# A change to a kernel

A Trainium2 kernel in raw Bass. Each change is traced through the code before it is run; then its result is given, and at the end why.

## The inputs

From the reference program:

~~~python
kernel_name = 'mk_gnn_preln_d2_gnn_r8_118a41'
~~~

The reference program's inputs, by name, type and shape:

~~~text
x: float32 [12500, 128]
src: int32 [200000]
dst: int32 [200000]
edge_attr_50: float32 [200000, 50]
L0_gnn_W_rel: float32 [128, 128]
L0_gnn_W_root: float32 [128, 128]
L0_gnn_b_rel: float32 [128]
L1_gnn_We1: float32 [50, 128]
L1_gnn_be1: float32 [128]
L1_gnn_We2: float32 [128, 128]
L1_gnn_be2: float32 [128]
L1_gnn_Wn1: float32 [128, 128]
L1_gnn_bn1: float32 [128]
L1_gnn_Wn2: float32 [128, 128]
L1_gnn_bn2: float32 [128]
~~~

## The kernel

This version passes the check below.

~~~python
from contextlib import ExitStack
import concourse.bass as bass
from concourse import mybir
F32 = mybir.dt.float32
I32 = mybir.dt.int32
ALU = mybir.AluOpType
ACT = mybir.ActivationFunctionType
AX = mybir.AxisListType
P = 128
N_NODES = 12500
N_EDGES = 200000
D = 128
D_EDGE = 50
EPS = 1e-5
TB = 4
BLOCK = TB * P
N_BLOCKS = -(-N_EDGES // BLOCK)
U = 17
ITERS = N_BLOCKS // U
assert ITERS * U == N_BLOCKS
GROUPS = -(-N_NODES // BLOCK)
N_PAD = GROUPS * BLOCK
BLOCKS_PAD = 512
BASE_MAX = N_PAD - P
HALF = 9
EF_BLOCKS = 3
EF_GROUPS = -(-U // EF_BLOCKS)
assert EF_GROUPS % 2 == 0
LATE = GROUPS - (ITERS - 1)
LATE_STEPS = -(-GROUPS // LATE)
assert LATE > 0 and BASE_MAX > N_NODES and LATE * LATE_STEPS - GROUPS < LATE
def build(nc, x, src_cols, dst_cols, dst_blocks, ef_blocks, w_rel_t, w_root_t, b_rel, we1, be1, we2, be2,
          wn1, bn1, wn2, bn2, out):
    h1_rows = nc.dram_tensor("h1_rows", (N_PAD, D), F32, kind="Internal").ap()
    y_rows = nc.dram_tensor("y_rows", (N_PAD, D), F32, kind="Internal").ap()
    lo_dram = nc.dram_tensor("lo_dram", (P, BLOCKS_PAD // P), I32, kind="Internal").ap()
    hi_dram = nc.dram_tensor("hi_dram", (P, BLOCKS_PAD // P), I32, kind="Internal").ap()
    def node_group(rows, g):
        return rows.rearrange("(g t p) f -> g p t f", t=TB, p=P)[bass.ds(g, 1)].rearrange("g p t f -> p (g t) f")
    with ExitStack() as ctx:
        def sb(name, shape, dt=F32):
            return ctx.enter_context(nc.sbuf_tensor(name, shape, dt))
        def bank(name):
            return ctx.enter_context(nc.psum_tensor(name, [P, TB * P], F32))
        def sem(name):
            return ctx.enter_context(nc.semaphore(name))
        agg = [sb("agg0", [P, N_PAD]), sb("agg1", [P, N_PAD])]
        rows = sb("rows", [P, U, TB, D])
        onehot = sb("onehot", [P, 2, TB, P])
        idx = sb("idx", [P, U * TB], I32)
        dst_sb = sb("dst_sb", [P, N_BLOCKS, TB], I32)
        dst_rel = sb("dst_rel", [P, N_BLOCKS, TB])
        blk_sb = agg[1][:, 0:BLOCKS_PAD // P * BLOCK].bitcast(I32).rearrange("p (c e) -> p c e", e=BLOCK)
        lo_sb = sb("lo_sb", [P, BLOCKS_PAD // P], I32)
        hi_sb = sb("hi_sb", [P, BLOCKS_PAD // P], I32)
        base_all = sb("base_all", [P, BLOCKS_PAD], I32)
        hi_row = sb("hi_row", [1, BLOCKS_PAD], I32)
        base_row = sb("base_row", [1, BLOCKS_PAD], I32)
        diff_row = sb("diff_row", [1, BLOCKS_PAD], I32)
        due_row = sb("due_row", [1, N_BLOCKS], I32)
        span = sb("span", [1, 2], I32)
        plan = sb("plan", [1, 2], I32)
        iota_i = sb("iota_i", [P, P], I32)
        part_i = sb("part_i", [P, 1], I32)
        iota_f = sb("iota_f", [P, P])
        part_f = sb("part_f", [P, 1])
        ident = sb("ident", [P, P])
        eps = sb("eps", [P, 1])
        w_rel_sb, w_root_sb = sb("w_rel_sb", [D, D]), sb("w_root_sb", [D, D])
        we1_sb, we2_sb = sb("we1_sb", [D_EDGE, D]), sb("we2_sb", [D, D])
        wn1_sb, wn2_sb = sb("wn1_sb", [D, D]), sb("wn2_sb", [D, D])
        be1_col, bn1_col = sb("be1_col", [D, 1]), sb("bn1_col", [D, 1])
        b_rel_all, be2_all, bn2_all = sb("b_rel_all", [P, D]), sb("be2_all", [P, D]), sb("bn2_all", [P, D])
        e_stats, e_mv = sb("e_stats", [P, U, TB, 6]), sb("e_mv", [P, U, TB, 2])
        e_std, e_rstd, e_shift = sb("e_std", [P, U, TB]), sb("e_rstd", [P, U, TB]), sb("e_shift", [P, U, TB])
        n_stats, n_mv = sb("n_stats", [P, LATE, TB, 6]), sb("n_mv", [P, LATE, TB, 2])
        n_std, n_rstd = sb("n_std", [P, LATE, TB]), sb("n_rstd", [P, LATE, TB])
        n_shift = sb("n_shift", [P, LATE, TB])
        xs, ys = sb("xs", [P, LATE, TB, D]), sb("ys", [P, LATE, TB, D])
        def node_sets(name, k):
            return [sb(name, [P, TB, D])[:, :, :]] + [rows[:, (LATE - 1) * k + r, :, :] for r in range(LATE - 1)]
        def flat(sets):
            return [s.rearrange("p t f -> p (t f)") for s in sets]
        hs, h1s = node_sets("hs", 0), node_sets("h1s", 1)
        hT, aggT = flat(node_sets("hT", 2)), flat(node_sets("aggT", 3))
        ef = [sb("ef_a", [D_EDGE, EF_BLOCKS, BLOCK]), sb("ef_b", [D_EDGE, EF_BLOCKS, BLOCK])]
        hidden = sb("hidden", [P, 2, BLOCK])
        iota_ps = bank("iota_ps")
        seg = [bank("seg_a"), bank("seg_b")]
        hid_ps, ew_ps = bank("hid_ps"), bank("ew_ps")
        node_t, node_o = [bank("node_t"), hid_ps, ew_ps], [bank("node_o"), *seg]
        assert LATE <= 3
        s_idx_a, s_idx_b = sem("s_idx_a"), sem("s_idx_b")
        s_dst, s_blk, s_lo_out, s_hi_out = sem("s_dst"), sem("s_blk"), sem("s_lo_out"), sem("s_hi_out")
        s_lohi, s_lohi_back = sem("s_lohi"), sem("s_lohi_back")
        s_wts = sem("s_wts")
        s_iota, s_const, s_setup, s_plan = sem("s_iota"), sem("s_const"), sem("s_setup"), sem("s_plan")
        s_ident, s_pass = sem("s_ident"), sem("s_pass")
        s_rows = [[sem(f"s_rows{l}_{u}") for u in range(U)] for l in range(2)]
        s_seg = [sem("s_seg_done0"), sem("s_seg_done1")]
        s_acc = [sem("s_acc_done0"), sem("s_acc_done1")]
        s_onehot = [sem("s_onehot0"), sem("s_onehot1")]
        s_bn, s_recip, s_add = sem("s_bn"), sem("s_recip"), sem("s_add")
        s_stats, s_std, s_shift, s_h = sem("s_stats"), sem("s_std"), sem("s_shift"), sem("s_h")
        s_ef = [sem("s_ef_a"), sem("s_ef_b")]
        s_hid, s_silu, s_ew, s_msg = sem("s_hid_done"), sem("s_silu"), sem("s_ew_done"), sem("s_msg")
        s_nx, s_nh, s_nhT, s_nT, s_nbias = sem("s_nx"), sem("s_nh"), sem("s_nhT"), sem("s_nT"), sem("s_nbias")
        s_nx1 = sem("s_nx1")
        s_nbn, s_nstats = [sem("s_nbn0"), sem("s_nbn1")], [sem("s_nstats0"), sem("s_nstats1")]
        s_nstd, s_nrecip = [sem("s_nstd0"), sem("s_nstd1")], [sem("s_nrecip0"), sem("s_nrecip1")]
        s_nshift = [sem("s_nshift0"), sem("s_nshift1")]
        s_no, s_nh1, s_ny, s_h1_out, s_y_out = sem("s_no"), sem("s_nh1"), sem("s_ny"), sem("s_h1_out"), sem("s_y_out")
        s_my, s_mhid, s_msilu, s_mo, s_mbias = sem("s_my"), sem("s_mhid"), sem("s_msilu"), sem("s_mo"), sem("s_mbias")
        s_mout, s_out = sem("s_mout"), sem("s_out")
        block = ctx.enter_context(nc.Block())
        N_WTS = 11
        def done(i, u):
            return i * U + (U + u + 1)
        def slot_free(i, u, slots):
            if u >= slots:
                return done(i, u - slots)
            return done(i, max(v for v in range(U) if v % slots == u % slots) - U)
        def hold(eng, s, value):
            eng.wait_ge(s, value)
            eng.nop(nofuse=True)
        def load_plan(eng):
            eng.wait_ge(s_plan, 1)
            passes = eng.value_load(plan[0:1, 0:1], min_val=1, max_val=-(-N_PAD // P) + 1)
            n_late = eng.value_load(plan[0:1, 1:2], min_val=1, max_val=LATE_STEPS)
            return passes, n_late
        def loop_group(it):
            return (it + (GROUPS - 1)) % GROUPS
        def late_groups(j):
            return [(j * LATE + (GROUPS - LATE + r)) % GROUPS for r in range(LATE)]
        def side_by_side(updates):
            for u in sorted(updates[0]):
                for steps in updates:
                    steps[u]()
        def updates(passes, n_late):
            return passes * ITERS + n_late * LATE
        @block.sync
        def _(sp):
            def load_idx(it, first, last, s):
                sp.dma_start(idx[:, first * TB:last * TB],
                             src_cols[:, bass.ds(it * (U * TB) + first * TB, (last - first) * TB)]).then_inc(s, 16)
            load_idx(0, 0, HALF, s_idx_a)
            load_idx(0, HALF, U, s_idx_b)
            sp.dma_start(blk_sb[:, :, :], dst_blocks.rearrange("p (c e) -> p c e", e=BLOCK)).then_inc(s_blk, 16)
            sp.dma_start(dst_sb[:, :, :], dst_cols.rearrange("p (k t) -> p k t", t=TB)).then_inc(s_dst, 16)
            sp.wait_ge(s_lohi, 2)
            sp.dma_start(lo_dram, lo_sb[:, :]).then_inc(s_lo_out, 16)
            sp.dma_start(hi_dram, hi_sb[:, :]).then_inc(s_hi_out, 16)
            lo_row = lo_dram.rearrange("p c -> (p c)").rearrange("(a k) -> a k", a=1)
            sp.wait_ge(s_lo_out, 16)
            sp.dma_start(base_row[:, :], lo_row).then_inc(s_lohi_back, 16)
            sp.dma_start(base_all[:, :], lo_row.to_broadcast([P, BLOCKS_PAD])).then_inc(s_lohi_back, 16)
            sp.wait_ge(s_hi_out, 16)
            sp.dma_start(hi_row[:, :], hi_dram.rearrange("p c -> (p c)").rearrange("(a k) -> a k", a=1)
                         ).then_inc(s_lohi_back, 16)
            for dst, w in ((w_rel_sb, w_rel_t), (w_root_sb, w_root_t), (we1_sb, we1), (we2_sb, we2),
                           (wn1_sb, wn1), (wn2_sb, wn2), (be1_col, be1), (bn1_col, bn1)):
                sp.dma_start(dst[:, :], w).then_inc(s_wts, 16)
            for dst, b in ((b_rel_all, b_rel), (be2_all, be2), (bn2_all, bn2)):
                sp.dma_start(dst[:, :], b.to_broadcast([P, D])).then_inc(s_wts, 16)
            passes, n_late = load_plan(sp)
            def node_x(groups, n):
                hold(sp, s_ny, n + 1)
                for r, g in enumerate(groups):
                    sp.dma_start(xs[:, r, :, :], node_group(x, g)).then_inc(s_nx, 16)
            with sp.Fori(0, passes) as p:
                with sp.Fori(0, ITERS) as it:
                    i = p * ITERS + it
                    node_x([loop_group(it)], i)
                    for u in range(HALF):
                        hold(sp, s_rows[0][u], i * (16 * TB) + 16 * TB)
                    load_idx(it + 1, 0, HALF, s_idx_a)
                    for u in range(HALF, U):
                        hold(sp, s_rows[0][u], i * (16 * TB) + 16 * TB)
                    load_idx(it + 1, HALF, U, s_idx_b)
            with sp.Fori(0, n_late) as j:
                node_x(late_groups(j), passes * ITERS + j * LATE)
            hold(sp, s_y_out, updates(passes, n_late) * 16)
            def node_y(groups, n):
                hold(sp, s_mout, n + 1)
                for r, g in enumerate(groups):
                    sp.dma_start(ys[:, r, :, :], node_group(y_rows, g)).then_inc(s_my, 16)
            with sp.Fori(0, passes) as p:
                with sp.Fori(0, ITERS) as it:
                    i = p * ITERS + it
                    node_y([loop_group(it)], i)
                    for u in range(HALF):
                        hold(sp, s_rows[1][u], i * (16 * TB) + 16 * TB)
                    load_idx(it + 1, 0, HALF, s_idx_a)
                    for u in range(HALF, U):
                        hold(sp, s_rows[1][u], i * (16 * TB) + 16 * TB)
                    load_idx(it + 1, HALF, U, s_idx_b)
            with sp.Fori(0, n_late) as j:
                node_y(late_groups(j), passes * ITERS + j * LATE)
        @block.gpsimd
        def _(pool):
            nc.gpsimd.iota(iota_i[:, :], pattern=[[1, P]], base=0, channel_multiplier=0)
            nc.gpsimd.iota(part_i[:, :], pattern=[[0, 1]], base=0, channel_multiplier=1)
            nc.gpsimd.iota(due_row[:, :], pattern=[[BLOCK, ITERS], [0, U]], base=0,
                           channel_multiplier=0).then_inc(s_iota, 1)
            passes_so_far = pool.alloc_register("passes_so_far")
            pool.reg_mov(passes_so_far, 1)
            def gather(layer, table, i, loads_before):
                for u in range(U):
                    if u == 0:
                        hold(pool, s_idx_a, (loads_before + i) * 16 + 16)
                    if u == HALF:
                        hold(pool, s_idx_b, (loads_before + i) * 16 + 16)
                    hold(pool, s_seg[layer], slot_free(i, u, U))
                    for t in range(TB):
                        j = u * TB + t
                        pool.indirect_dma_start(
                            out=rows[:, u, t, :], out_offset=None, in_=table,
                            in_offset=bass.IndirectOffsetOnAxis(ap=idx[:, j:j + 1], axis=0),
                        ).then_inc(s_rows[layer][u], 16)
            with pool.Fori(0, passes_so_far) as p:
                with pool.Fori(0, ITERS) as it:
                    gather(0, x, p * ITERS + it, 0)
                hold(pool, s_plan, 1)
                pool.reg_load(passes_so_far, plan[0:1, 0:1])
            passes, n_late = load_plan(pool)
            hold(pool, s_h1_out, updates(passes, n_late) * 16)
            hold(pool, s_ny, updates(passes, n_late) + 1)
            with pool.Fori(0, passes) as p:
                with pool.Fori(0, ITERS) as it:
                    gather(1, h1_rows, p * ITERS + it, passes * ITERS)
        @block.tensor
        def _(pe):
            pe.sem_inc(s_seg[0], U)
            pe.sem_inc(s_seg[1], U)
            pe.sem_inc(s_hid, U)
            pe.sem_inc(s_ew, U)
            passes, n_late = load_plan(pe)
            pe.wait_ge(s_wts, 16 * N_WTS)
            pe.wait_ge(s_ident, 1)
            def segment_sum(layer, i, u):
                pe.wait_ge(s_acc[layer], slot_free(i, u, 2))
                for t in range(TB):
                    mm = pe.matmul(seg[u % 2][:, 0:P], rows[:, u, t, :], onehot[:, u % 2, t, :],
                                   start=(t == 0), stop=(t == TB - 1))
                mm.then_inc(s_seg[layer], 1)
            def node_update0(n, r):
                def transpose():
                    pe.wait_ge(s_nh, n + 1)
                    for t in range(TB):
                        tr = pe.transpose(node_t[r][:, t * P:(t + 1) * P], hs[r][:, t, :], ident[:, :])
                    tr.then_inc(s_nhT, 1)
                def product():
                    pe.wait_ge(s_nT, n + 1)
                    for t in range(TB):
                        o = node_o[r][:, t * D:(t + 1) * D]
                        pe.matmul(o, hT[r][:, t * P:(t + 1) * P], w_root_sb[:, :], start=True, stop=False)
                        mm = pe.matmul(o, aggT[r][:, t * P:(t + 1) * P], w_rel_sb[:, :], start=False, stop=True)
                    mm.then_inc(s_no, 1)
                return {7: transpose, 9: product}
            with pe.Fori(0, passes) as p:
                with pe.Fori(0, ITERS) as it:
                    i = p * ITERS + it
                    steps = node_update0(i, 0)
                    for u in range(U):
                        if u in steps:
                            steps[u]()
                        pe.wait_ge(s_onehot[0], i * U + u + 1)
                        pe.wait_ge(s_h, i * U + u + 1)
                        segment_sum(0, i, u)
            hold(pe, s_acc[0], done(passes * ITERS, -1))
            with pe.Fori(0, n_late) as j:
                side_by_side([node_update0(passes * ITERS + j * LATE + r, r) for r in range(LATE)])
            def edge_hidden(i, u):
                g, k = u // EF_BLOCKS, u % EF_BLOCKS
                if k == 0:
                    pe.wait_ge(s_ef[g % 2], i * (8 * EF_GROUPS) + 16 * (g // 2 + 1))
                pe.matmul(hid_ps[:, :], we1_sb[:, :], ef[g % 2][:, k, :], start=True, stop=True).then_inc(s_hid, 1)
            def edge_weights(i, u):
                pe.wait_ge(s_silu, i * U + u + 1)
                for t in range(TB):
                    mm = pe.matmul(ew_ps[:, t * D:(t + 1) * D], hidden[:, u % 2, t * P:(t + 1) * P], we2_sb[:, :],
                                   start=True, stop=True)
                mm.then_inc(s_ew, 1)
            HIDDEN_AT = 2
            def node_update1(g, n, r, acc_done):
                def hidden_layer():
                    hold(pe, s_acc[1], acc_done)
                    pe.matmul(node_t[r][:, :], wn1_sb[:, :], agg[1][:, bass.ds(g * BLOCK, BLOCK)],
                              start=True, stop=True).then_inc(s_mhid, 1)
                def product():
                    pe.wait_ge(s_msilu, n + 1)
                    for t in range(TB):
                        mm = pe.matmul(node_o[r][:, t * D:(t + 1) * D], hT[r][:, t * P:(t + 1) * P], wn2_sb[:, :],
                                       start=True, stop=True)
                    mm.then_inc(s_mo, 1)
                return {HIDDEN_AT: hidden_layer, 5: product}
            with pe.Fori(0, passes) as p:
                with pe.Fori(0, ITERS) as it:
                    i = p * ITERS + it
                    steps = node_update1(loop_group(it), i, 0, done(i, HIDDEN_AT - 1))
                    edge_hidden(i, 0)
                    for u in range(U):
                        edge_weights(i, u)
                        if u + 1 < U:
                            edge_hidden(i, u + 1)
                        if u in steps:
                            steps[u]()
                        pe.wait_ge(s_msg, i * U + u + 1)
                        segment_sum(1, i, u)
            with pe.Fori(0, n_late) as j:
                side_by_side([node_update1(g, passes * ITERS + j * LATE + r, r, done(passes * ITERS, -1))
                              for r, g in enumerate(late_groups(j))])
        @block.scalar
        def _(act):
            passes, n_late = load_plan(act)
            act.wait_ge(s_const, 1)
            act.wait_ge(s_wts, 16 * N_WTS)
            def edge_std(i, u):
                act.wait_ge(s_stats, i * U + u + 1)
                nc.scalar.activation(e_std[:, u, :], e_mv[:, u, :, 1], ACT.Sqrt, bias=eps[:, :]).then_inc(s_std, 1)
            def edge_relu(i, u):
                act.wait_ge(s_shift, i * U + u + 1)
                for t in range(TB):
                    op = nc.scalar.activation(rows[:, u, t, :], rows[:, u, t, :], ACT.Relu,
                                              bias=e_shift[:, u, t:t + 1], scale=e_rstd[:, u, t:t + 1])
                op.then_inc(s_h, 1)
            def node_std(n, r, ln):
                act.wait_ge(s_nstats[ln], n + 1)
                nc.scalar.activation(n_std[:, r, :], n_mv[:, r, :, 1], ACT.Sqrt, bias=eps[:, :]).then_inc(s_nstd[ln], 1)
            def node_relu(dst, n, r, ln):
                act.wait_ge(s_nshift[ln], n + 1)
                for t in range(TB):
                    op = nc.scalar.activation(dst[:, t, :], xs[:, r, t, :], ACT.Relu,
                                              bias=n_shift[:, r, t:t + 1], scale=n_rstd[:, r, t:t + 1])
                op.then_inc((s_nh, s_nh1)[ln], 1)
            TURN_AT = 8
            def node_update0(g, n, r, acc_done, issued):
                def turned():
                    act.wait_ge(s_nhT, n + 1)
                    nc.scalar.activation(hT[r], node_t[r][:, :], ACT.Copy)
                    act.wait_ge(s_acc[0], acc_done)
                    nc.scalar.activation(aggT[r], agg[0][:, bass.ds(g * BLOCK, BLOCK)],
                                         ACT.Copy).then_inc(s_nT, 1)
                def h1():
                    node_relu(h1s[r], n, r, 1)
                    act.wait_ge(s_nh1, n + 1)
                    act.dma_start(node_group(h1_rows, g), h1s[r]).then_inc(s_h1_out, 16)
                def y():
                    act.wait_ge(s_ny, n + 2)
                    act.dma_start(node_group(y_rows, g), ys[:, r, :, :]).then_inc(s_y_out, 16)
                def stored():
                    act.wait_ge(s_h1_out, issued * 16)
                    act.wait_ge(s_y_out, issued * 16)
                return {4: lambda: node_std(n, r, 0), 6: lambda: node_relu(hs[r], n, r, 0), TURN_AT: turned,
                        11: lambda: node_std(n, r, 1), 13: h1, 15: y, 16: stored}
            with act.Fori(0, passes) as p:
                with act.Fori(0, ITERS) as it:
                    i = p * ITERS + it
                    steps = node_update0(loop_group(it), i, 0, done(i, TURN_AT - 1), i + 1)
                    edge_std(i, 0)
                    for u in range(U):
                        if u in steps:
                            steps[u]()
                        edge_relu(i, u)
                        if u + 1 < U:
                            edge_std(i, u + 1)
            hold(act, s_seg[0], done(passes * ITERS, -1))
            with act.Fori(0, n_late) as j:
                n = passes * ITERS + j * LATE
                side_by_side([node_update0(g, n + r, r, done(passes * ITERS, -1), n + LATE)
                              for r, g in enumerate(late_groups(j))])
            def node_update1(g, n, r, issued):
                def hidden_layer():
                    act.wait_ge(s_mhid, n + 1)
                    nc.scalar.activation(hT[r], node_t[r][:, :], ACT.Silu, bias=bn1_col[:, :]).then_inc(s_msilu, 1)
                def result():
                    act.wait_ge(s_mout, n + 2)
                    act.dma_start(node_group(out, g), xs[:, r, :, :]).then_inc(s_out, 16)
                def stored():
                    act.wait_ge(s_out, issued * 16)
                return {3: hidden_layer, 9: result, 14: stored}
            def load_ef(it, g):
                first, last = g * EF_BLOCKS, min((g + 1) * EF_BLOCKS, U)
                act.dma_start(ef[g % 2][:, 0:last - first, :],
                              ef_blocks[bass.ds(it * U + first, last - first)].rearrange("k c e -> c k e")
                              ).then_inc(s_ef[g % 2], 16)
            load_ef(0, 0)
            load_ef(0, 1)
            with act.Fori(0, passes) as p:
                with act.Fori(0, ITERS) as it:
                    i = p * ITERS + it
                    steps = node_update1(loop_group(it), i, 0, i + 1)
                    for u in range(U):
                        act.wait_ge(s_hid, done(i, u))
                        act.wait_ge(s_ew, slot_free(i, u, 2))
                        nc.scalar.activation(hidden[:, u % 2, :], hid_ps[:, :], ACT.Silu,
                                             bias=be1_col[:, :]).then_inc(s_silu, 1)
                        g = u // EF_BLOCKS
                        if u == min((g + 1) * EF_BLOCKS, U) - 1:
                            load_ef(it + (g + 2) // EF_GROUPS, (g + 2) % EF_GROUPS)
                        if u in steps:
                            steps[u]()
            for g in range(2):
                hold(act, s_ef[g], passes * (8 * EF_GROUPS * ITERS) + 16)
            with act.Fori(0, n_late) as j:
                n = passes * ITERS + j * LATE
                side_by_side([node_update1(g, n + r, r, n + LATE) for r, g in enumerate(late_groups(j))])
        @block.vector
        def _(dve):
            v = nc.vector
            dve.sem_inc(s_acc[0], U)
            dve.sem_inc(s_acc[1], U)
            dve.sem_inc(s_ny, 1)
            dve.sem_inc(s_mout, 1)
            v.memset(eps[:, :], EPS).then_inc(s_const, 1)
            dve.wait_ge(s_iota, 1)
            v.tensor_copy(iota_ps[:, 0:P], iota_i[:, :])
            v.tensor_copy(iota_f[:, :], iota_i[:, :])
            v.tensor_copy(part_f[:, :], part_i[:, :]).then_inc(s_setup, 1)
            dve.wait_ge(s_setup, 1)
            v.tensor_scalar(ident[:, :], iota_f[:, :], part_f[:, 0:1], None, ALU.is_equal).then_inc(s_ident, 1)
            dve.wait_ge(s_blk, 16)
            v.tensor_reduce(lo_sb[:, :], blk_sb[:, :, :], AX.X, ALU.min).then_inc(s_lohi, 1)
            v.tensor_reduce(hi_sb[:, :], blk_sb[:, :, :], AX.X, ALU.max).then_inc(s_lohi, 1)
            v.memset(agg[0][:, :], 0.0)
            dve.wait_ge(s_lohi_back, 48)
            v.tensor_tensor(diff_row[:, :], hi_row[:, :], base_row[:, :], ALU.subtract).then_inc(s_setup, 1)
            dve.wait_ge(s_setup, 2)
            v.tensor_reduce(span[:, 0:1], diff_row[:, :], AX.X, ALU.max).then_inc(s_setup, 1)
            dve.wait_ge(s_setup, 3)
            v.tensor_tensor(diff_row[:, 0:N_BLOCKS], base_row[:, 0:N_BLOCKS], due_row[:, :],
                            ALU.subtract).then_inc(s_setup, 1)
            v.tensor_scalar(plan[:, 0:1], span[:, 0:1], 7, None, ALU.arith_shift_right).then_inc(s_setup, 1)
            dve.wait_ge(s_setup, 5)
            v.tensor_reduce(span[:, 1:2], diff_row[:, 0:N_BLOCKS], AX.X, ALU.min).then_inc(s_setup, 1)
            dve.wait_ge(s_setup, 6)
            v.tensor_scalar(plan[:, 0:1], plan[:, 0:1], 1.0, None, ALU.add).then_inc(s_setup, 1)
            v.tensor_scalar(span[:, 1:2], span[:, 1:2], 0.0, 1.0 - LATE_STEPS, ALU.is_ge, ALU.mult).then_inc(s_setup, 1)
            dve.wait_ge(s_setup, 8)
            v.tensor_scalar(plan[:, 1:2], span[:, 1:2], float(LATE_STEPS), None, ALU.add).then_inc(s_plan, 1)
            passes, n_late = load_plan(dve)
            dve.wait_ge(s_dst, 16)
            def window_targets():
                return v.tensor_tensor(dst_rel[:, :, :], dst_sb[:, :, :],
                                       base_all[:, 0:N_BLOCKS].unsqueeze(2).to_broadcast([P, N_BLOCKS, TB]),
                                       ALU.subtract)
            def next_pass(n):
                v.tensor_scalar(dst_rel[:, :, :], dst_rel[:, :, :], float(P), None, ALU.subtract)
                v.tensor_scalar(base_row[:, :], base_row[:, :], float(P), float(BASE_MAX), ALU.add,
                                ALU.min).then_inc(s_pass, 1)
                dve.wait_ge(s_pass, n)
            def one_hot(layer, i, it, u):
                dve.wait_ge(s_seg[layer], slot_free(i, u, 2))
                v.tensor_tensor(onehot[:, u % 2, :, :],
                                iota_ps[:, 0:P].unsqueeze(1).to_broadcast([P, TB, P]),
                                dst_rel[:, bass.ds(it * U + u, 1), :].rearrange("p k t -> p (k t)").unsqueeze(2)
                                .to_broadcast([P, TB, P]),
                                ALU.is_equal).then_inc(s_onehot[layer], 1)
            def add_window(layer, i, it, u):
                base = dve.value_load(base_row[0:1, bass.ds(it * U + u, 1)], min_val=0, max_val=BASE_MAX)
                window = agg[layer][:, bass.ds(base, P)]
                dve.wait_ge(s_seg[layer], done(i, u))
                dve.wait_ge(s_acc[layer], done(i, u - 1))
                v.tensor_tensor(window, seg[u % 2][:, 0:P], window, ALU.add).then_inc(s_acc[layer], 1)
            def edge_stats(i, u):
                dve.wait_ge(s_rows[0][u], i * (16 * TB) + 16 * TB)
                for t in range(TB):
                    op = v.bn_stats(e_stats[:, u, t, :], rows[:, u, t, :])
                op.then_inc(s_bn, 1)
                hold(dve, s_bn, i * U + u + 1)
                for t in range(TB):
                    op = v.bn_aggr(e_mv[:, u, t, :], e_stats[:, u, t, :])
                op.then_inc(s_stats, 1)
            def edge_shift(i, u):
                dve.wait_ge(s_std, i * U + u + 1)
                v.reciprocal(e_rstd[:, u, :], e_std[:, u, :]).then_inc(s_recip, 1)
                dve.wait_ge(s_recip, i * U + u + 1)
                v.scalar_tensor_tensor(e_shift[:, u, :], e_mv[:, u, :, 0], -1.0, e_rstd[:, u, :],
                                       ALU.mult, ALU.mult).then_inc(s_shift, 1)
            def node_stats(n, r, ln):
                for t in range(TB):
                    op = v.bn_stats(n_stats[:, r, t, :], xs[:, r, t, :])
                op.then_inc(s_nbn[ln], 1)
                hold(dve, s_nbn[ln], n + 1)
                for t in range(TB):
                    op = v.bn_aggr(n_mv[:, r, t, :], n_stats[:, r, t, :])
                op.then_inc(s_nstats[ln], 1)
            def node_shift(n, r, ln):
                dve.wait_ge(s_nstd[ln], n + 1)
                v.reciprocal(n_rstd[:, r, :], n_std[:, r, :]).then_inc(s_nrecip[ln], 1)
                dve.wait_ge(s_nrecip[ln], n + 1)
                v.scalar_tensor_tensor(n_shift[:, r, :], n_mv[:, r, :, 0], -1.0, n_rstd[:, r, :],
                                       ALU.mult, ALU.mult).then_inc(s_nshift[ln], 1)
            def node_update0(n, r, loaded):
                def stats_x():
                    dve.wait_ge(s_nx, loaded * 16)
                    node_stats(n, r, 0)
                def x1():
                    dve.wait_ge(s_no, n + 1)
                    o = node_o[r][:, :].rearrange("p (t f) -> p t f", t=TB)
                    v.tensor_tensor(o, o, b_rel_all[:, :].unsqueeze(1).to_broadcast([P, TB, D]),
                                    ALU.add).then_inc(s_nbias, 1)
                    dve.wait_ge(s_nbias, n + 1)
                    v.tensor_tensor(xs[:, r, :, :], o, xs[:, r, :, :], ALU.add).then_inc(s_nx1, 1)
                    dve.wait_ge(s_nx1, n + 1)
                    node_stats(n, r, 1)
                def y():
                    dve.wait_ge(s_nh1, n + 1)
                    v.tensor_tensor(ys[:, r, :, :], xs[:, r, :, :], h1s[r], ALU.add).then_inc(s_ny, 1)
                return {2: stats_x, 4: lambda: node_shift(n, r, 0), 9: x1, 11: lambda: node_shift(n, r, 1), 13: y}
            window_targets().then_inc(s_setup, 1)
            dve.wait_ge(s_setup, 9)
            with dve.Fori(0, passes) as p:
                with dve.Fori(0, ITERS) as it:
                    i = p * ITERS + it
                    steps = node_update0(i, 0, i + 1)
                    edge_stats(i, 0)
                    edge_stats(i, 1)
                    edge_shift(i, 0)
                    for u in range(U):
                        one_hot(0, i, it, u)
                        if u + 2 < U:
                            edge_stats(i, u + 2)
                        if u + 1 < U:
                            edge_shift(i, u + 1)
                        add_window(0, i, it, u)
                        if u in steps:
                            steps[u]()
                next_pass(p + 1)
            with dve.Fori(0, n_late) as j:
                n = passes * ITERS + j * LATE
                side_by_side([node_update0(n + r, r, n + LATE) for r in range(LATE)])
            v.memset(agg[1][:, :], 0.0)
            window_targets()
            v.tensor_copy(base_row[:, :], base_all[0:1, :]).then_inc(s_setup, 1)
            dve.wait_ge(s_setup, 10)
            def message(i, u):
                dve.wait_ge(s_ew, done(i, u))
                ew = ew_ps[:, :].rearrange("p (t f) -> p t f", t=TB)
                v.tensor_tensor(ew, ew, be2_all[:, :].unsqueeze(1).to_broadcast([P, TB, D]),
                                ALU.add).then_inc(s_add, 1)
                dve.wait_ge(s_add, i * U + u + 1)
                dve.wait_ge(s_rows[1][u], i * (16 * TB) + 16 * TB)
                v.tensor_tensor(rows[:, u, :, :], ew, rows[:, u, :, :], ALU.mult).then_inc(s_msg, 1)
            def node_update1(n, r, loaded):
                def result():
                    dve.wait_ge(s_mo, n + 1)
                    o = node_o[r][:, :].rearrange("p (t f) -> p t f", t=TB)
                    v.tensor_tensor(o, o, bn2_all[:, :].unsqueeze(1).to_broadcast([P, TB, D]),
                                    ALU.add).then_inc(s_mbias, 1)
                    dve.wait_ge(s_mbias, n + 1)
                    dve.wait_ge(s_my, loaded * 16)
                    v.tensor_tensor(xs[:, r, :, :], o, ys[:, r, :, :], ALU.add).then_inc(s_mout, 1)
                return {8: result}
            with dve.Fori(0, passes) as p:
                with dve.Fori(0, ITERS) as it:
                    i = p * ITERS + it
                    steps = node_update1(i, 0, i + 1)
                    for u in range(U):
                        one_hot(1, i, it, u)
                        message(i, u)
                        add_window(1, i, it, u)
                        if u in steps:
                            steps[u]()
                next_pass(passes + p + 1)
            with dve.Fori(0, n_late) as j:
                n = passes * ITERS + j * LATE
                side_by_side([node_update1(n + r, r, n + LATE) for r in range(LATE)])
def kernel(x, src, dst, edge_attr_50, L0_gnn_W_rel, L0_gnn_W_root, L0_gnn_b_rel, L1_gnn_We1, L1_gnn_be1,
           L1_gnn_We2, L1_gnn_be2, L1_gnn_Wn1, L1_gnn_bn1, L1_gnn_Wn2, L1_gnn_bn2):
    import numpy as np
    import concourse.bacc as bacc
    from concourse.bass_utils import run_bass_kernel_spmd as run
    edges_pad = N_BLOCKS * BLOCK
    x_pad = np.zeros((N_PAD, D), np.float32)
    x_pad[:N_NODES] = x
    src_pad = np.zeros(edges_pad, np.int32)
    src_pad[:N_EDGES] = src
    dst_pad = np.full(BLOCKS_PAD * BLOCK, N_NODES, np.int32)
    dst_pad[:N_EDGES] = dst
    ef_pad = np.zeros((edges_pad, D_EDGE), np.float32)
    ef_pad[:N_EDGES] = edge_attr_50
    src_cols = src_pad.reshape(-1, P).T
    ef_cols = ef_pad.reshape(N_BLOCKS, BLOCK, D_EDGE).transpose(0, 2, 1)
    arrays = {
        "x": x_pad,
        "src_cols": np.concatenate([src_cols, src_cols[:, :U * TB]], axis=1),
        "dst_cols": dst_pad[:edges_pad].reshape(-1, P).T,
        "dst_blocks": dst_pad.reshape(P, -1),
        "ef_blocks": np.concatenate([ef_cols, ef_cols[:2 * EF_BLOCKS]]),
        "w_rel_t": np.asarray(L0_gnn_W_rel).T, "w_root_t": np.asarray(L0_gnn_W_root).T,
        "b_rel": np.asarray(L0_gnn_b_rel)[None, :],
        "we1": L1_gnn_We1, "be1": np.asarray(L1_gnn_be1)[:, None],
        "we2": L1_gnn_We2, "be2": np.asarray(L1_gnn_be2)[None, :],
        "wn1": L1_gnn_Wn1, "bn1": np.asarray(L1_gnn_bn1)[:, None],
        "wn2": L1_gnn_Wn2, "bn2": np.asarray(L1_gnn_bn2)[None, :],
    }
    arrays = {name: np.ascontiguousarray(a) for name, a in arrays.items()}
    nc = bacc.Bacc("TRN2", target_bir_lowering=False, num_devices=1)
    args = [nc.dram_tensor(name, a.shape, mybir.dt.from_np(a.dtype), kind="ExternalInput").ap()
            for name, a in arrays.items()]
    out = nc.dram_tensor("out", (N_PAD, D), F32, kind="ExternalOutput").ap()
    build(nc, *args, out)
    got = run(nc, [arrays], core_ids=[0])
    return got.results[0]["out"][:N_NODES]
~~~

## The check

Each version is built for the chip and then run in the instruction-level simulator with its race detector on. The run must end, and the outputs must be finite and agree with the reference within bounds. A version can fail by a data race, a semaphore race, a deadlock, NaN or inf, wrong values, a read of memory that it has not written, or a refusal by the build. The simulator fills memory that was never written with NaN and refuses most reads of bytes that still belong to an earlier tile.

## Change 1, to the kernel above

~~~diff
--- before.py
+++ after.py
@@ -24,6 +24,7 @@
 BASE_MAX = N_PAD - P
 HALF = 9
 EF_BLOCKS = 3
+HOT = 3
 EF_GROUPS = -(-U // EF_BLOCKS)
 assert EF_GROUPS % 2 == 0
 LATE = GROUPS - (ITERS - 1)
@@ -46,7 +47,7 @@
             return ctx.enter_context(nc.semaphore(name))
         agg = [sb("agg0", [P, N_PAD]), sb("agg1", [P, N_PAD])]
         rows = sb("rows", [P, U, TB, D])
-        onehot = sb("onehot", [P, 2, TB, P])
+        onehot = sb("onehot", [P, HOT, TB, P])
         idx = sb("idx", [P, U * TB], I32)
         dst_sb = sb("dst_sb", [P, N_BLOCKS, TB], I32)
         dst_rel = sb("dst_rel", [P, N_BLOCKS, TB])
@@ -54,7 +55,7 @@
         lo_sb = sb("lo_sb", [P, BLOCKS_PAD // P], I32)
         hi_sb = sb("hi_sb", [P, BLOCKS_PAD // P], I32)
         base_all = sb("base_all", [P, BLOCKS_PAD], I32)
-        hi_row = sb("hi_row", [1, BLOCKS_PAD], I32)
+        hi_row = agg[1][0:1, BLOCKS_PAD // P * BLOCK:BLOCKS_PAD // P * BLOCK + BLOCKS_PAD].bitcast(I32)
         base_row = sb("base_row", [1, BLOCKS_PAD], I32)
         diff_row = sb("diff_row", [1, BLOCKS_PAD], I32)
         due_row = sb("due_row", [1, N_BLOCKS], I32)
@@ -87,8 +88,9 @@
         hidden = sb("hidden", [P, 2, BLOCK])
         iota_ps = bank("iota_ps")
         seg = [bank("seg_a"), bank("seg_b")]
-        hid_ps, ew_ps = bank("hid_ps"), bank("ew_ps")
-        node_t, node_o = [bank("node_t"), hid_ps, ew_ps], [bank("node_o"), *seg]
+        hid_ps, ew_ps = [bank("hid_a"), bank("hid_b")], [bank("ew_a"), bank("ew_b")]
+        node = bank("node")
+        node_t, node_o = [node, hid_ps[0], ew_ps[0]], [node, *seg]
         assert LATE <= 3
         s_idx_a, s_idx_b = sem("s_idx_a"), sem("s_idx_b")
         s_dst, s_blk, s_lo_out, s_hi_out = sem("s_dst"), sem("s_blk"), sem("s_lo_out"), sem("s_hi_out")
@@ -232,15 +234,12 @@
         def _(pe):
             pe.sem_inc(s_seg[0], U)
             pe.sem_inc(s_seg[1], U)
-            pe.sem_inc(s_hid, U)
-            pe.sem_inc(s_ew, U)
             passes, n_late = load_plan(pe)
             pe.wait_ge(s_wts, 16 * N_WTS)
             pe.wait_ge(s_ident, 1)
-            def segment_sum(layer, i, u):
-                pe.wait_ge(s_acc[layer], slot_free(i, u, 2))
-                for t in range(TB):
-                    mm = pe.matmul(seg[u % 2][:, 0:P], rows[:, u, t, :], onehot[:, u % 2, t, :],
+            def segment_sum(layer, u):
+                for t in range(TB):
+                    mm = pe.matmul(seg[u % 2][:, 0:P], rows[:, u, t, :], onehot[:, u % HOT, t, :],
                                    start=(t == 0), stop=(t == TB - 1))
                 mm.then_inc(s_seg[layer], 1)
             def node_update0(n, r):
@@ -266,7 +265,8 @@
                             steps[u]()
                         pe.wait_ge(s_onehot[0], i * U + u + 1)
                         pe.wait_ge(s_h, i * U + u + 1)
-                        segment_sum(0, i, u)
+                        pe.wait_ge(s_acc[0], slot_free(i, u, 2))
+                        segment_sum(0, u)
             hold(pe, s_acc[0], done(passes * ITERS, -1))
             with pe.Fori(0, n_late) as j:
                 side_by_side([node_update0(passes * ITERS + j * LATE + r, r) for r in range(LATE)])
@@ -274,16 +274,18 @@
                 g, k = u // EF_BLOCKS, u % EF_BLOCKS
                 if k == 0:
                     pe.wait_ge(s_ef[g % 2], i * (8 * EF_GROUPS) + 16 * (g // 2 + 1))
-                pe.matmul(hid_ps[:, :], we1_sb[:, :], ef[g % 2][:, k, :], start=True, stop=True).then_inc(s_hid, 1)
+                pe.matmul(hid_ps[u % 2][:, :], we1_sb[:, :], ef[g % 2][:, k, :], start=True, stop=True
+                          ).then_inc(s_hid, 1)
             def edge_weights(i, u):
-                pe.wait_ge(s_silu, i * U + u + 1)
-                for t in range(TB):
-                    mm = pe.matmul(ew_ps[:, t * D:(t + 1) * D], hidden[:, u % 2, t * P:(t + 1) * P], we2_sb[:, :],
-                                   start=True, stop=True)
+                pe.wait_ge(s_silu, i * U + (u + 1))
+                for t in range(TB):
+                    mm = pe.matmul(ew_ps[u % 2][:, t * D:(t + 1) * D], hidden[:, u % 2, t * P:(t + 1) * P],
+                                   we2_sb[:, :], start=True, stop=True)
                 mm.then_inc(s_ew, 1)
             HIDDEN_AT = 2
             def node_update1(g, n, r, acc_done):
                 def hidden_layer():
+                    pe.wait_ge(s_mout, n + 1)
                     hold(pe, s_acc[1], acc_done)
                     pe.matmul(node_t[r][:, :], wn1_sb[:, :], agg[1][:, bass.ds(g * BLOCK, BLOCK)],
                               start=True, stop=True).then_inc(s_mhid, 1)
@@ -294,19 +296,28 @@
                                        start=True, stop=True)
                     mm.then_inc(s_mo, 1)
                 return {HIDDEN_AT: hidden_layer, 5: product}
+            edge_hidden(0, 0)
+            edge_hidden(0, 1)
+            edge_weights(0, 0)
             with pe.Fori(0, passes) as p:
                 with pe.Fori(0, ITERS) as it:
                     i = p * ITERS + it
                     steps = node_update1(loop_group(it), i, 0, done(i, HIDDEN_AT - 1))
-                    edge_hidden(i, 0)
                     for u in range(U):
-                        edge_weights(i, u)
-                        if u + 1 < U:
-                            edge_hidden(i, u + 1)
                         if u in steps:
                             steps[u]()
-                        pe.wait_ge(s_msg, i * U + u + 1)
-                        segment_sum(1, i, u)
+                        if u + 2 < U:
+                            edge_hidden(i, u + 2)
+                            edge_weights(i, u + 1)
+                        elif u + 1 < U:
+                            edge_weights(i, u + 1)
+                            edge_hidden(i + 1, u + 2 - U)
+                        else:
+                            edge_hidden(i + 1, u + 2 - U)
+                        pe.wait_ge(s_msg, i * U + (u + 1))
+                        segment_sum(1, u)
+                        if u + 1 == U:
+                            edge_weights(i + 1, 0)
             with pe.Fori(0, n_late) as j:
                 side_by_side([node_update1(g, passes * ITERS + j * LATE + r, r, done(passes * ITERS, -1))
                               for r, g in enumerate(late_groups(j))])
@@ -386,15 +397,16 @@
                               ).then_inc(s_ef[g % 2], 16)
             load_ef(0, 0)
             load_ef(0, 1)
+            def edge_silu(i, u):
+                act.wait_ge(s_hid, i * U + (u + 1))
+                nc.scalar.activation(hidden[:, u % 2, :], hid_ps[u % 2][:, :], ACT.Silu,
+                                     bias=be1_col[:, :]).then_inc(s_silu, 1)
             with act.Fori(0, passes) as p:
                 with act.Fori(0, ITERS) as it:
                     i = p * ITERS + it
                     steps = node_update1(loop_group(it), i, 0, i + 1)
                     for u in range(U):
-                        act.wait_ge(s_hid, done(i, u))
-                        act.wait_ge(s_ew, slot_free(i, u, 2))
-                        nc.scalar.activation(hidden[:, u % 2, :], hid_ps[:, :], ACT.Silu,
-                                             bias=be1_col[:, :]).then_inc(s_silu, 1)
+                        edge_silu(i, u)
                         g = u // EF_BLOCKS
                         if u == min((g + 1) * EF_BLOCKS, U) - 1:
                             load_ef(it + (g + 2) // EF_GROUPS, (g + 2) % EF_GROUPS)
@@ -402,6 +414,9 @@
                             steps[u]()
             for g in range(2):
                 hold(act, s_ef[g], passes * (8 * EF_GROUPS * ITERS) + 16)
+            edge_silu(passes * ITERS, 0)
+            edge_silu(passes * ITERS, 1)
+            hold(act, s_ew, passes * ITERS * U + 1)
             with act.Fori(0, n_late) as j:
                 n = passes * ITERS + j * LATE
                 side_by_side([node_update1(g, n + r, r, n + LATE) for r, g in enumerate(late_groups(j))])
@@ -449,9 +464,8 @@
                 v.tensor_scalar(base_row[:, :], base_row[:, :], float(P), float(BASE_MAX), ALU.add,
                                 ALU.min).then_inc(s_pass, 1)
                 dve.wait_ge(s_pass, n)
-            def one_hot(layer, i, it, u):
-                dve.wait_ge(s_seg[layer], slot_free(i, u, 2))
-                v.tensor_tensor(onehot[:, u % 2, :, :],
+            def one_hot(layer, it, u):
+                v.tensor_tensor(onehot[:, u % HOT, :, :],
                                 iota_ps[:, 0:P].unsqueeze(1).to_broadcast([P, TB, P]),
                                 dst_rel[:, bass.ds(it * U + u, 1), :].rearrange("p k t -> p (k t)").unsqueeze(2)
                                 .to_broadcast([P, TB, P]),
@@ -518,7 +532,8 @@
                     edge_stats(i, 1)
                     edge_shift(i, 0)
                     for u in range(U):
-                        one_hot(0, i, it, u)
+                        dve.wait_ge(s_seg[0], slot_free(i, u, HOT))
+                        one_hot(0, it, u)
                         if u + 2 < U:
                             edge_stats(i, u + 2)
                         if u + 1 < U:
@@ -534,13 +549,15 @@
             window_targets()
             v.tensor_copy(base_row[:, :], base_all[0:1, :]).then_inc(s_setup, 1)
             dve.wait_ge(s_setup, 10)
-            def message(i, u):
-                dve.wait_ge(s_ew, done(i, u))
-                ew = ew_ps[:, :].rearrange("p (t f) -> p t f", t=TB)
+            def edge_bias(i, u):
+                dve.wait_ge(s_ew, i * U + (u + 1))
+                ew = ew_ps[u % 2][:, :].rearrange("p (t f) -> p t f", t=TB)
                 v.tensor_tensor(ew, ew, be2_all[:, :].unsqueeze(1).to_broadcast([P, TB, D]),
                                 ALU.add).then_inc(s_add, 1)
-                dve.wait_ge(s_add, i * U + u + 1)
+            def message(i, u):
+                dve.wait_ge(s_add, i * U + (u + 1))
                 dve.wait_ge(s_rows[1][u], i * (16 * TB) + 16 * TB)
+                ew = ew_ps[u % 2][:, :].rearrange("p (t f) -> p t f", t=TB)
                 v.tensor_tensor(rows[:, u, :, :], ew, rows[:, u, :, :], ALU.mult).then_inc(s_msg, 1)
             def node_update1(n, r, loaded):
                 def result():
@@ -556,10 +573,18 @@
                 with dve.Fori(0, ITERS) as it:
                     i = p * ITERS + it
                     steps = node_update1(i, 0, i + 1)
+                    edge_bias(i, 0)
+                    one_hot(1, it, 0)
                     for u in range(U):
-                        one_hot(1, i, it, u)
                         message(i, u)
-                        add_window(1, i, it, u)
+                        if u + 1 < U:
+                            one_hot(1, it, u + 1)
+                        if u > 0:
+                            add_window(1, i, it, u - 1)
+                        if u + 1 < U:
+                            edge_bias(i, u + 1)
+                        else:
+                            add_window(1, i, it, u)
                         if u in steps:
                             steps[u]()
                 next_pass(passes + p + 1)
~~~

### Trace

1. Hunks in order.
   - `HOT = 3` is new, and `onehot` grows from two slots to three.
   - `hi_row` becomes an int32 view of `agg[1]`, partition 0, columns 2048 to 2559.
   - `hid_ps` and `ew_ps` become two banks each, and one bank `node` serves as both `node_t[0]` and `node_o[0]`.
   - The `sem_inc`s of `s_hid` and `s_ew` by U go, ACT's `s_hid` wait and DVE's `s_ew` wait change to `i * U + (u + 1)`, and ACT's `s_ew` wait before each silu goes.
   - `segment_sum` loses its `s_acc` wait, which stays only in layer 0. `one_hot` loses its `s_seg` wait in the same way.
   - `edge_hidden` and `edge_weights` pick banks by `u % 2`.
   - PE `node_update1.hidden_layer` gains `pe.wait_ge(s_mout, n + 1)`.
   - The layer 1 PE loop is pipelined ahead, with a prologue and wrap-around work.
   - ACT gets `edge_silu`, two extra calls after the loop, and a hold on `s_ew`.
   - DVE splits `message` into `edge_bias` and `message`, and delays `add_window` by one block.

2. Constants: N_BLOCKS = 391, U = 17, ITERS = 23, GROUPS = 25, N_PAD = 12800, LATE = 3, LATE_STEPS = 9.

3. Space. `onehot` adds 2048 bytes per partition and the removed `hi_row` frees 2048, so the SBUF total is unchanged. PSUM holds iota, seg ×2, hid ×2, ew ×2 and node. That is 8 banks of 2 KiB, exactly the 8 the Trainium skill gives in its PSUM page.

4. Does `hi_row` collide with `blk_sb`? `blk_sb` takes columns 0 to 2047 and `hi_row` starts at 2048. It is written by the DMA counted in `s_lohi_back`, and `dve.wait_ge(s_lohi_back, 48)` precedes its read. The memset of `agg[1]` comes after layer 0 on DVE, well past `dve.wait_ge(s_setup, 2)`. This is clean.

5. Layer 0 with the shared `node` bank. `transpose` writes it and ACT copies it to `hT`, then increments `s_nT` on the following activation. `product` waits for `s_nT >= n + 1` before writing the bank. DVE reads it in `x1` and waits on `s_nx1`. The next transpose needs `s_nh`, which needs a later `s_nshift[0]` that DVE issues after that wait. The order holds.

6. Layer 0 one-hots: `slot_free(i, u, 3)` for u = 0, 1, 2 gives the previous trip's blocks 15, 16, 14, the last users of slots 0, 1, 2. For u = 5 it gives block 2. Correct.

7. Layer 1 hidden banks.
   - Block u+2 overwrites `hid_ps[u % 2]` at trip u. PE already passed `s_silu` for block u inside `edge_weights(i, u)`.
   - U is odd, so block 16 and the next block 0 share bank 0. At u = 15 the `elif` runs `edge_weights(i, 16)` first, which waits for silu 16, and then `edge_hidden(i + 1, 0)`.
   - At u = 16, `edge_hidden(i + 1, 1)` takes bank 1, last read by silu 15.
   - `hidden[0]` is rewritten by the next silu 0 only after the `s_hid` of a matmul issued behind `edge_weights(i, 16)`. The tensor page says matmuls complete in program order, which closes this.

8. `ew_ps`: `edge_weights(i, u + 1)` follows the previous trip's `s_msg` wait for block u-1, the last reader of that bank. At the wrap, `edge_weights(i + 1, 0)` comes after the wait for message 16. Clean.

9. Removed waits in layer 1.
   - One-hot 4 rewrites slot 1, last read by segment sum 1. DVE at trip 3 runs `one_hot` for 4 after `add_window` 1 at trip 2, which waited for that sum.
   - At the wrap, slot 0's last user is block 15 and slot 1's is block 16. Both were added at trip 16.
   - Segment sum 2 writes seg bank 0 after message 2, which stands behind `add_window` 0 on DVE. The vector queue is strict FIFO, and one-hot u also stands before message u.

10. Do the loop's steps block one another? PE at u = 2 needs `s_acc[1] >= done(i, 1)`, so `add_window` 1. DVE issues that at trip 2 after message 2, which needs `edge_weights(i, 2)`, issued by PE at u = 1. At i = 0, `s_mout >= 1` is met by `dve.sem_inc(s_mout, 1)`. At i = 1 it needs result 0, made at DVE trip 8 of i = 0. The last loop trip, n = passes·23 − 1, waits for n + 1, which results up to n − 1 give. The loop runs.

11. `edge_hidden` reads `ef` for trip i + 1. Group 0 of it is loaded at u = 14, and its wait is `(i+1)*48 + 16`. After the last trip this uses the padded blocks, and ACT runs the two extra `edge_silu` calls, so the PE wait in the last `edge_weights` is met.

12. Now the layer 1 late loop on PE. `side_by_side` goes through the keys in order and calls every r for each key. PE's order is therefore hidden_layer r = 0, r = 1, r = 2, then product r = 0, 1, 2. Let B = passes·23. After the loop `s_mout` is 1 + B.
    - r = 0: n = B, the wait is for B + 1, met.
    - r = 1: n = B + 1, the wait is for B + 2. What makes B + 2? Only `result` for n = B on DVE, which begins with `dve.wait_ge(s_mo, n + 1)`, so `s_mo >= B + 1`. That increment is in `product` for r = 0, behind this very wait on PE.

13. Can another instruction raise `s_mout`? The code has only the initial `sem_inc` and the `then_inc` in `result`. A semaphore wait on PE holds its later instructions, so product r = 0 is never issued. DVE stays on `s_mo`, ACT passes the `s_mhid` wait only for r = 0 and stops for r = 1, and PE stays on `s_mout`. `n_late` is at least 1, so the late loop always runs.

14. Weighing. The pipelined main loop, the bank sharing and the removed waits all close. The cycle between `s_mout` at r = 1 and `s_mo` at r = 0 is certain on every schedule, for any input. No race or illegal operand was found ahead of it. The forecast is a deadlock in the first trip of layer 1's late loop.

Verdict before the run: it deadlocks (chance of passing: 2 in 100).

### Result

The version deadlocked.

~~~text
DeadlockException: Deadlock detected!
simulate(): machine quiescent with 7 timeline(s) still parked — deadlock:
  Core 0: DVE waits for PE, PE waits for DVE.
  The program has branches, so an instruction said to be still to come may never run.
  Core 0: DVE is stuck at I-4013 (TensorTensor, kernel.py:566): s_mo (Sem192) is 23 and must be >= 24. PE I-1662 (Matmult, kernel.py:295) would add 1, but comes 10 instructions after I-1630, where PE is stuck; 2 more instructions would add to it.
  Core 0: PE is stuck at I-1630 (EventSemaphore, just before kernel.py:290): s_mout (Sem194) is 24 and must be >= 25. DVE I-4020 (TensorTensor, kernel.py:570) would add 1, but comes 2 instructions after I-4013, where DVE is stuck; 2 more instructions would add to it.
  Core 0: SP is stuck at I-4047 (EventSemaphore): barrier_Pool_Activation_PE_DVE_SP_release (Sem97) is 0 and must be >= 1. PL I-4050 (EventSemaphore) would add 4, but comes 1 instruction after I-4049, where PL is stuck.
  Core 0: ACT is stuck at I-2249 (Activation, kernel.py:386): s_mhid (Sem190) is 24 and must be >= 25. PE I-1625 (Matmult, kernel.py:290) adds 1 on each pass of its loop, and PE is stuck in that loop at I-1630; 2 more instructions would add to it.
  Core 0: PL is stuck at I-4049 (EventSemaphore): barrier_Pool_Activation_PE_DVE_SP_gather (Sem96) is 1 and must be >= 4. ACT I-4040 (Drain) would add 1, but comes 15 instructions after I-2249, where ACT is stuck; 2 more instructions would add to it.
~~~

## Trying a fix

Steps 12 and 13 found it: with B = 23, PE's `s_mout` is 24 and needs 25 for r = 1, while DVE's `s_mo` is 23 and needs 24. Only r = 0 shares bank `node`, so only it needs the wait.

~~~diff
--- before.py
+++ after.py
@@ -286,5 +286,6 @@
             def node_update1(g, n, r, acc_done):
                 def hidden_layer():
-                    pe.wait_ge(s_mout, n + 1)
+                    if r == 0:
+                        pe.wait_ge(s_mout, n + 1)
                     hold(pe, s_acc[1], acc_done)
                     pe.matmul(node_t[r][:, :], wn1_sb[:, :], agg[1][:, bass.ds(g * BLOCK, BLOCK)],
~~~

For r = 0 the late loop waits only for results of earlier trips, so the cycle is gone and `node` stays guarded. The risk is the unguarded banks: `hid_ps[0]` and `ew_ps[0]` were released by the `s_silu` and `s_msg` waits, and in later trips by `s_msilu` before `product`. Products into `seg` follow ACT's `s_mout` waits. Late-loop code not yet run could hide a fault, but a pass is expected. Chance of passing: 90 in 100.

The patched version passed the check.

The run confirms that the wait at r = 0 alone clears the cycle and that layer 1's late loop ends with right values; on a chip the patched version was not run. It cures the fault and gives up no part of the change: r = 1 and r = 2 still follow r = 0's wait in PE's program. The run does not show whether `n_late` was 1 or 9, so reuse of `node` between late steps may be untested.

## Why change 1 failed

The rule comes from the code's order: a wait on PE may ask only for counts whose increments do not depend on PE's own later instructions. The main loop keeps it, since there a whole trip's `product` precedes the next `hidden_layer`; the late loop breaks it at r = 1.

Before the change no such wait was needed. `node_t[0]` and `node_o[0]` were separate banks, and `product` was held back from `result`'s reads by ACT, which waits for `s_mout` before it stores and only then reaches the next `s_msilu`.

A chip would hang too (not run): no increment can arrive.

The trace in hindsight. The forecast was right, and steps 12 and 13 decided it.

Step 14's "the bank sharing" left a check unwritten: the late loop's reuse of `hid_ps[0]` against the trailing `edge_silu(passes * ITERS, 0)`. It holds, because PE's last `edge_weights` waits for that call's `s_silu` increment. The call `edge_silu(passes * ITERS, 1)` reads `hid_ps[1]`, a bank that the late loop does not use. The patched version passed with no further wait there. The first result settles the cycle in the late loop, and it shows that layer 1's main loop ran to its end.

To carry over. When a per-item wait is added to a helper that another loop calls for several items side by side, compute its value for every item and check that the increment does not stand later on the waiting engine or behind something that does.
